# Placement of the first maxima transpose within the lead sequence that prepares the next batch's attention maxima

A Trainium2 kernel in raw Bass, reviewed for correctness before it was run.

## The reference

~~~python
import numpy as np
import jax
import jax.numpy as jnp
def _softmax(x, axis=-1):
    return jax.nn.softmax(x, axis=axis)
def _gelu(x):
    return jax.nn.gelu(x, approximate=True)
def _silu(x):
    return jax.nn.silu(x)
def _sigmoid(x):
    return jax.nn.sigmoid(x)
def _layernorm(x, axis=-1, eps=1e-05):
    m = jnp.mean(x, axis=axis, keepdims=True)
    v = jnp.var(x, axis=axis, keepdims=True)
    return (x - m) / jnp.sqrt(v + eps)
def _scatter_add(tgt, idx, src, axis=0):
    return tgt.at[idx].add(src)
def _segment_sum(src, seg, n):
    return jax.ops.segment_sum(src, seg, n)
kernel_name = 'mk_seq_preln_d1_jaxref_r8_98aaf1'
def setup_inputs(seed: int=0):
    np.random.seed(seed)
    _w = jnp.asarray
    def _L0_attn_setup():
        import jax, jax.numpy as jnp
        import numpy as np
        N_HEAD = 16
        L_PARAM = 2
        def _build_sets(T, Lp):
            sets = []
            L = 2 ** Lp
            while L <= T:
                for i in range(T // L):
                    sets.append((i * L, (i + 1) * L - 1))
                L *= 2
            return np.asarray(sets, dtype=np.int32)
        def _get_slice(x_cum, l_idx, r_idx):
            r = x_cum[:, :, r_idx, :]
            l = x_cum[:, :, l_idx - 1, :] * (l_idx >= 1)[None, None, :, None]
            return r - l
        key = jax.random.key(seed)
        k1, k2, k3 = jax.random.split(key, 3)
        B, T, C = (2, 256, 128)
        x = jax.random.normal(k1, (B, T, C), dtype=jnp.float32)
        W_attn = jax.random.normal(k2, (3 * C, C), dtype=jnp.float32) * 0.02
        W_proj = jax.random.normal(k3, (C, C), dtype=jnp.float32) * 0.02
        return {'x': x, 'W_attn': W_attn, 'W_proj': W_proj}
    _L0_attn_in = _L0_attn_setup()
    def _L0_ffn_setup():
        import jax, jax.numpy as jnp
        import numpy as np
        HIDDEN = 128
        MOE_INTER = 64
        SHARED_INTER = 256
        N_EXPERTS = 32
        TOP_K = 6
        N_GROUP = 8
        TOPK_GROUP = 4
        ROUTED_SCALE = 2.5
        def _relu2(x):
            return jnp.square(jax.nn.relu(x))
        def _router(x, gate_w, e_bias):
            T = x.shape[0]
            logits = x.astype(jnp.float32) @ gate_w.astype(jnp.float32).T
            scores = jax.nn.sigmoid(logits)
            sc = scores + e_bias[None, :]
            g = sc.reshape(T, N_GROUP, N_EXPERTS // N_GROUP)
            group_scores = jax.lax.top_k(g, 2)[0].sum(-1)
            group_idx = jax.lax.top_k(group_scores, TOPK_GROUP)[1]
            group_mask = jnp.zeros_like(group_scores).at[jnp.arange(T)[:, None], group_idx].set(1.0)
            score_mask = jnp.repeat(group_mask, N_EXPERTS // N_GROUP, axis=1)
            masked = jnp.where(score_mask > 0, sc, 0.0)
            topk_idx = jax.lax.stop_gradient(jax.lax.top_k(masked, TOP_K)[1])
            topk_w = jnp.take_along_axis(scores, topk_idx, axis=1)
            topk_w = topk_w / (topk_w.sum(-1, keepdims=True) + 1e-20)
            topk_w = topk_w * ROUTED_SCALE
            return (topk_idx, topk_w)
        if __name__ == '__main__':
            out = reference(**setup_inputs())
            print(out.shape, out.dtype)
        key = jax.random.key(seed)
        ks = jax.random.split(key, 6)
        s = 0.02
        return {'hidden_states': jax.random.normal(ks[0], (2, 128, HIDDEN), jnp.float32), 'gate_w': jax.random.normal(ks[1], (N_EXPERTS, HIDDEN), jnp.float32) * s, 'e_bias': jnp.zeros((N_EXPERTS,), jnp.float32), 'up_w': jax.random.normal(ks[2], (N_EXPERTS, MOE_INTER, HIDDEN), jnp.float32) * s, 'down_w': jax.random.normal(ks[3], (N_EXPERTS, HIDDEN, MOE_INTER), jnp.float32) * s, 'shared_up_w': jax.random.normal(ks[4], (SHARED_INTER, HIDDEN), jnp.float32) * s, 'shared_down_w': jax.random.normal(ks[5], (HIDDEN, SHARED_INTER), jnp.float32) * s}
    _L0_ffn_in = _L0_ffn_setup()
    _d = {'L0_attn_x': _L0_attn_in['x'], 'L0_attn_W_attn': _L0_attn_in['W_attn'], 'L0_attn_W_proj': _L0_attn_in['W_proj'], 'L0_ffn_gate_w': _L0_ffn_in['gate_w'], 'L0_ffn_e_bias': _L0_ffn_in['e_bias'], 'L0_ffn_up_w': _L0_ffn_in['up_w'], 'L0_ffn_down_w': _L0_ffn_in['down_w'], 'L0_ffn_shared_up_w': _L0_ffn_in['shared_up_w'], 'L0_ffn_shared_down_w': _L0_ffn_in['shared_down_w']}
    _x0 = _d['L0_attn_x']
    _d['L0_attn_x'] = jax.random.normal(jax.random.fold_in(jax.random.key(seed), 1), (4, 1024, 128), dtype=_x0.dtype)
    del _x0
    return _d
def reference(L0_attn_x, L0_attn_W_attn, L0_attn_W_proj, L0_ffn_gate_w, L0_ffn_e_bias, L0_ffn_up_w, L0_ffn_down_w, L0_ffn_shared_up_w, L0_ffn_shared_down_w):
    def _L0_attn_ref(x, W_attn, W_proj):
        import jax, jax.numpy as jnp
        import numpy as np
        N_HEAD = 16
        L_PARAM = 2
        def _build_sets(T, Lp):
            sets = []
            L = 2 ** Lp
            while L <= T:
                for i in range(T // L):
                    sets.append((i * L, (i + 1) * L - 1))
                L *= 2
            return np.asarray(sets, dtype=np.int32)
        def _get_slice(x_cum, l_idx, r_idx):
            r = x_cum[:, :, r_idx, :]
            l = x_cum[:, :, l_idx - 1, :] * (l_idx >= 1)[None, None, :, None]
            return r - l
        B, T, C = x.shape
        nh, hs = (N_HEAD, C // N_HEAD)
        scale = 1.0 / np.sqrt(hs).astype(np.float32)
        qkv = x @ W_attn.T
        q, k, v = jnp.split(qkv, 3, axis=2)
        q = q.reshape(B, T, nh, hs).transpose(0, 2, 1, 3)
        k = k.reshape(B, T, nh, hs).transpose(0, 2, 1, 3)
        v = v.reshape(B, T, nh, hs).transpose(0, 2, 1, 3)
        k_cum = jnp.cumsum(k, axis=2)
        v_cum = jnp.cumsum(v, axis=2)
        sets = _build_sets(T, L_PARAM)
        l_idx = jnp.asarray(sets[:, 0])
        r_idx = jnp.asarray(sets[:, 1])
        K = _get_slice(k_cum, l_idx, r_idx)
        V = _get_slice(v_cum, l_idx, r_idx)
        t = jnp.arange(T)
        mask = t[:, None] >= r_idx[None, :]
        att_logits = jnp.einsum('bhtd,bhsd->bhts', q, K) * scale
        att_logits = jnp.where(mask[None, None], att_logits, -jnp.inf)
        Lmin = 2 ** L_PARAM
        tail_len = t % Lmin + 1
        l_tail = t - tail_len + 1
        K_tail = _get_slice(k_cum, l_tail, t)
        V_tail = _get_slice(v_cum, l_tail, t)
        att_tail = jnp.sum(q * K_tail, axis=-1) * scale
        logits = jnp.concatenate([att_logits, att_tail[..., None]], axis=-1)
        att = jax.nn.softmax(logits, axis=-1)
        out = jnp.einsum('bhts,bhsd->bhtd', att[..., :-1], V) + att[..., -1:] * V_tail
        out = out.transpose(0, 2, 1, 3).reshape(B, T, C)
        return out @ W_proj.T
    def _L0_ffn_ref(hidden_states, gate_w, e_bias, up_w, down_w, shared_up_w, shared_down_w):
        import jax, jax.numpy as jnp
        import numpy as np
        HIDDEN = 128
        MOE_INTER = 64
        SHARED_INTER = 256
        N_EXPERTS = 32
        TOP_K = 6
        N_GROUP = 8
        TOPK_GROUP = 4
        ROUTED_SCALE = 2.5
        def _relu2(x):
            return jnp.square(jax.nn.relu(x))
        def _router(x, gate_w, e_bias):
            T = x.shape[0]
            logits = x.astype(jnp.float32) @ gate_w.astype(jnp.float32).T
            scores = jax.nn.sigmoid(logits)
            sc = scores + e_bias[None, :]
            g = sc.reshape(T, N_GROUP, N_EXPERTS // N_GROUP)
            group_scores = jax.lax.top_k(g, 2)[0].sum(-1)
            group_idx = jax.lax.top_k(group_scores, TOPK_GROUP)[1]
            group_mask = jnp.zeros_like(group_scores).at[jnp.arange(T)[:, None], group_idx].set(1.0)
            score_mask = jnp.repeat(group_mask, N_EXPERTS // N_GROUP, axis=1)
            masked = jnp.where(score_mask > 0, sc, 0.0)
            topk_idx = jax.lax.stop_gradient(jax.lax.top_k(masked, TOP_K)[1])
            topk_w = jnp.take_along_axis(scores, topk_idx, axis=1)
            topk_w = topk_w / (topk_w.sum(-1, keepdims=True) + 1e-20)
            topk_w = topk_w * ROUTED_SCALE
            return (topk_idx, topk_w)
        if __name__ == '__main__':
            out = reference(**setup_inputs())
            print(out.shape, out.dtype)
        B, S, H = hidden_states.shape
        x = hidden_states.reshape(-1, H)
        T = x.shape[0]
        topk_idx, topk_w = _router(x, gate_w, e_bias)
        combine = jnp.zeros((T, N_EXPERTS), topk_w.dtype).at[jnp.arange(T)[:, None], topk_idx].add(topk_w)
        h = _relu2(jnp.einsum('th,eih->tei', x, up_w))
        h = h * combine[:, :, None]
        moe_out = jnp.einsum('tei,ehi->th', h, down_w)
        shared = _relu2(x @ shared_up_w.T) @ shared_down_w.T
        return (moe_out + shared).reshape(B, S, H)
    x = L0_attn_x
    x = x + _L0_attn_ref(_layernorm(x, axis=-1), L0_attn_W_attn, L0_attn_W_proj)
    x = x + _L0_ffn_ref(_layernorm(x, axis=-1), L0_ffn_gate_w, L0_ffn_e_bias, L0_ffn_up_w, L0_ffn_down_w, L0_ffn_shared_up_w, L0_ffn_shared_down_w)
    return x
_drawn_inputs = setup_inputs
def setup_inputs(seed=0):
    import zlib
    import numpy as np
    out = dict(_drawn_inputs(seed))
    spreads = {'L0_ffn_e_bias': (0.0, 0.76)}
    factors = {'L0_ffn_gate_w': 7.769,
     'L0_ffn_up_w': 6.093,
     'L0_ffn_down_w': 5.543,
     'L0_ffn_shared_up_w': 3.059,
     'L0_ffn_shared_down_w': 2.778}
    for name, (base, spread) in spreads.items():
        noise = np.random.default_rng([zlib.crc32(name.encode()), seed]).standard_normal(out[name].shape)
        drawn = base * np.exp(spread * noise) if base else spread * noise
        out[name] = jnp.asarray(drawn.astype(out[name].dtype))
    for name, factor in factors.items():
        out[name] = (out[name] * factor).astype(out[name].dtype)
    return out
~~~

## The kernel before

This version passed the check below.

Parts that the change does not touch are left out, as marked.

~~~python
import concourse.bass as bass
from concourse import mybir
from contextlib import ExitStack
import math
B, T, C = 4, 1024, 128
P = 128
NT = T // P
NH, HS = 16, 8
G, NG = 4, 4
NE, TOPK, NGRP, TOPG = 32, 6, 8, 4
GE = NE // NGRP
ROUTED_SCALE = 2.5
NCH = (NE * 64 + 256) // P
SCALE = 1.0 / float(HS) ** 0.5
BIG = 1e30
BLK = 64
NS = NT * BLK
WIN = 512
N_STAIR = 2 * (P // 4)
PART_PAIRS = [(0, 0), (0, 1), (1, 0), (1, 1), (0, 2), (2, 0)]
N_CONST = 3
HALF = 64
NPAIR = NH // 2
ROW_CONST = len(PART_PAIRS) * HS
K_RAW = ROW_CONST + N_CONST
K_SUB = K_RAW + 3
NW, WT = T // WIN, WIN // P
MAX_UNITS = [[((3,), 0, 2), ((2,), 0, 2), ((1, 0), 0, 2)],
             [((i,), q, 1) for i in (7, 6, 5, 4) for q in range(2)]]
def regions(w, n):
    tiles, _, nq = MAX_UNITS[w][n]
    out, at = [], 0
    for i in tiles:
        out.append((i, at, BLK * (i + 1)))
        at += BLK * (i + 1) * nq
    return out, at
EXP_UNITS, PV_STEPS = [[], []], [[], []]
for _w in range(NW):
    for _c in range(2 * _w + 2):
        _full = _c < 2 * _w + 1
        _t0, _n = (_w * WIN, WIN) if _full else (_c * 2 * P, 2 * P)
        for _h in ((0, 2) if _full else (0,)):
            EXP_UNITS[_w].append((_c, _h, 2 if _full else 4, _t0, _n))
        PV_STEPS[_w].append((_c, _t0, _n, len(EXP_UNITS[_w])))
NPT = 4
def numbering(units):
    return (lambda w, g, n: w * NG * len(units[0]) + g * len(units[w]) + n), NG * (len(units[0]) + len(units[1]))
pos_max, MAXN = numbering(MAX_UNITS)
pos_exp, EXPN = numbering(EXP_UNITS)
pos_pv, PVN = numbering(PV_STEPS)
POST_STEPS = ["norm", "aT", "proj", "stats", "apply", "xT", "logits", "score", "pairs", "groups", "experts",
              "weights", "parts", "cT"]
UNITS = NW * NCH
LAG = 3
Y0_AT = NCH + LAG + 3
CHUNKS = [16, 17] + list(range(16))
POST_AT = {v: [step] for v, step in zip((0, 2, 3, 4, 5, 7, 8, 9, 10, 11, 12, 13, 14, 16), POST_STEPS)}
PREP_AT = {15: ["ln_stats"], 17: ["ln_apply0"], 18: ["ln_apply1"], 19: ["f0", "f1"], 20: ["f4", "f5"], 21: ["tails_k", "f2"],
           22: ["sums_k", "f3", "f6"], 23: ["ksplit", "f7"], 24: ["qsplit0", "tails_v"], 25: ["qsplit1"], 26: ["prod", "sums_v"],
           27: ["f11"], 29: ["f8", "f9", "f10"]}
PREP_ALL = [st for u in sorted(PREP_AT) for st in PREP_AT[u]]
FILL_ORDER = [st for st in PREP_ALL if st[0] == "f"]
FILLS = len(FILL_ORDER)
fill_no = {st: n for n, st in enumerate(FILL_ORDER)}
LEAD_GROUPS = 2
LEAD = []
for _g in range(LEAD_GROUPS):
    LEAD += [("max", 0, _g, n) for n in range(len(MAX_UNITS[0]))] + [("mfin", 0, _g, 0)]
    if _g == 1:
        LEAD.insert(len(LEAD) - 4, ("mT", 0, 0, 0))
LEAD_FROM = 34
LEAD_AT = {}
for _n, _ev in enumerate(LEAD):
    LEAD_AT.setdefault(LEAD_FROM + _n * 6 // len(LEAD), []).append(_ev)
FFN_SLOTS = max(UNITS + LAG, max(LEAD_AT) + 1)
POST_TIME = {"norm": (0, 3.4, 0.4), "aT": (0.9, 0.6, 0), "proj": (1.3, 0.8, 0.8), "stats": (0, 2.8, 1.6), "apply": (0, 1.1, 1.1),
             "xT": (0.9, 1.3, 0.7), "logits": (0.4, 0.3, 0), "score": (0, 1.2, 1.2), "pairs": (0, 1.3, 1.3),
             "groups": (0, 1.7, 1.7), "experts": (0, 1.7, 1.7), "weights": (0, 0.5, 0.5), "parts": (0, 2.5, 0), "cT": (0.3, 0.6, 0)}
MISC_STEPS = ("aT", "proj", "xT", "logits", "cT")
EAGER = 0.0
POST_GAP = 1.2
SPAN, SHARE = 3.4, 0.45
FIRST = 12
PASS = 512 / 2400
FULL_POST = {"aT": 0.43, "proj": 0.85, "xT": 0.43, "logits": 0.2, "cT": 0.2}
def full_rows(kind, w, n):
    if kind == "pv":
        return 4 * PASS * PV_STEPS[w][n][2] / 512
    if kind == "exp":
        c, _, nh, _, nt = EXP_UNITS[w][n]
        return PASS * 0.25 * 4
    if kind == "max":
        return PASS * 0.25 * 2 * regions(w, n)[1] / 512
    if kind == "oT":
        return 0.43
    return FULL_POST.get(n, 0.0) if kind == "post" else 0.0
FILLERS = {}
RING = []
def attention_order():
    order, done = [], {}
    col = 0.45e-3
    free = {"pe": 0.0, "dve": 0.0, "act": 0.0, "misc": 0.0}
    maxes = [(w, g, n) for w in range(NW) for g in range(NG) if w or g >= LEAD_GROUPS for n in range(len(MAX_UNITS[w]))]
    exps = [(w, g, n) for w in range(NW) for g in range(NG) for n in range(len(EXP_UNITS[w]))]
    steps = [(w, g, k) for w in range(NW) for g in range(NG) for k in range(len(PV_STEPS[w]))]
    rows = [(w, g) for w in range(NW) for g in range(NG)][1:]
    turns, post = [], list(POST_STEPS)
    for g in range(LEAD_GROUPS):
        done["mfin", 0, g] = 0.0
    done["rows", 0, 0] = 0.0
    ring = lambda: done[RING[-3]] if len(RING) >= 3 else 0.0
    last_post = 0.0
    streamed = []
    def warm(ev, start, pe):
        has = sum(f for at, f in streamed if at > start + pe - SPAN) + full_rows(ev[0], ev[1], ev[3])
        n = max(0, math.ceil((SHARE * SPAN - has) / PASS))
        n = min(n, 3) if streamed else FIRST
        if n:
            FILLERS[ev] = n
            streamed.extend((start + j * PASS, PASS) for j in range(1, n + 1))
        streamed.append((start + pe, full_rows(ev[0], ev[1], ev[3])))
        return n * PASS
    def run(ev, start, pe, eng, t):
        order.append(ev)
        if ev[0] in ("max", "exp", "oT"):
            start += warm(ev, start, pe)
        else:
            streamed.append((start + pe, full_rows(ev[0], ev[1], ev[3])))
        free["pe"] = start + pe
        if not eng:
            return free["pe"]
        free[eng] = max(free[eng], free["pe"] + 0.3) + t
        return free[eng]
    while maxes or exps or steps or rows or turns or post:
        now, found = free["pe"], []
        if rows and ("mfin",) + rows[0] in done:
            found.append((max(now, done[("mfin",) + rows[0]] + 0.3, free["misc"]), 0, "mT"))
        if turns:
            found.append((max(now, done[("oevac",) + turns[0]] + 0.2, free["misc"]), 1, "oT"))
        if maxes:
            found.append((max(now, ring() + 0.1), 3 if not RING or RING[-1][0] == "exp" else 5, "max"))
        if steps:
            w, g, k = steps[0]
            need = ("exp", pos_exp(w, g, PV_STEPS[w][k][3]) - 1)
            if need in done:
                before = done.get(("oevac",) + divmod(NG * w + g - 1, NG), 0.0) if k == 0 else 0.0
                found.append((max(now, done[need] + 0.1, before + 0.1), 2, "pv"))
        if exps:
            w, g, n = exps[0]
            k = pos_pv(w, g, [x[0] for x in PV_STEPS[w]].index(EXP_UNITS[w][n][0]))
            if ("rows", w, g) in done and (k < NPT or ("pv", k - NPT) in done):
                tile = done["pv", k - NPT] if k >= NPT else 0.0
                found.append((max(now, done["rows", w, g], ring() + 0.1, tile), 4, "exp"))
        if post and (0, NG - 1) not in turns and ("oT", 0, NG - 1) in done:
            step = post[0]
            ready = done["post"] if "post" in done else done["oT", 0, NG - 1]
            at = max(now, ready + 0.1, last_post + POST_GAP, free["misc"] if step in MISC_STEPS else 0.0)
            found.append((at, 2, "post"))
        start, _, kind = min(found)
        if kind == "mT":
            w, g = rows.pop(0)
            free["misc"] = run(("mT", w, g, 0), start, 0.15, "dve", 0.2)
            done["rows", w, g] = free["misc"] + 3.2
        elif kind == "oT":
            w, g = turns.pop(0)
            free["misc"] = done["oT", w, g] = run(("oT", w, g, 0), start, 0.6, "dve", 0.3)
        elif kind == "max":
            w, g, n = maxes.pop(0)
            rows_of, cols = regions(w, n)
            RING.append(("max", pos_max(w, g, n)))
            done[RING[-1]] = run(("max", w, g, n), start, 0.2 + cols * col, "dve", 0.15 * len(rows_of) + 2 * cols * 1.05e-3)
            if n == len(MAX_UNITS[w]) - 1:
                order.append(("mfin", w, g, 0))
                free["dve"] += 0.15
                done["mfin", w, g] = free["dve"] + 1.2
                if g == NG - 1:
                    order.append(("tail", w, 0, 0))
        elif kind == "pv":
            w, g, k = steps.pop(0)
            done["pv", pos_pv(w, g, k)] = run(("pv", w, g, k), start, PV_STEPS[w][k][2] * 2.0e-3 + 0.08, None, 0)
            if k == len(PV_STEPS[w]) - 1:
                order.append(("oevac", w, g, 0))
                free["act"] = max(free["act"], free["pe"] + 0.1) + 0.5
                done["oevac", w, g] = free["act"]
                turns.append((w, g))
        elif kind == "exp":
            w, g, n = exps.pop(0)
            RING.append(("exp", pos_exp(w, g, n)))
            done[RING[-1]] = run(("exp", w, g, n), start, 512 * col + (0.3 if EXP_UNITS[w][n][0] // 2 == w else 0.15), "act", 0.95)
        else:
            step = post.pop(0)
            pe, rest, dve = POST_TIME[step]
            order.append(("post", 0, 0, step))
            last_post = start
            streamed.append((start + pe, full_rows("post", 0, step)))
            if pe:
                free["pe"] = start + pe
                start = free["pe"]
            if dve:
                free["dve"] = max(free["dve"], start) + dve
                done["post"] = free["dve"] + rest - dve
            else:
                done["post"] = start + rest
            if step in MISC_STEPS:
                free["misc"] = done["post"]
    return order
ORDER = attention_order()
LEADN = LEAD_GROUPS * len(MAX_UNITS[0])
PLACE = {u: n % 3 for n, u in enumerate(RING)}
PLACE.update({("max", u): 2 for u in range(LEADN)})
BEHIND = dict(zip(RING[3:], RING))
BEHIND[RING[2]] = ("max", LEADN - 1)
def misc_order():
    uses = [("mT", 0, 0), ("yT", 1, 0)]
    for kind, w, g, n in ORDER:
        if kind in ("mT", "oT"):
            uses.append((kind, w, g))
        if kind == "post" and n in ("aT", "proj", "xT", "logits", "cT"):
            uses.append((n, 0, 0))
    for v in range(UNITS):
        uses += [(st, 1, 0) for st in POST_AT.get(v, []) if st in ("aT", "proj", "xT", "logits", "cT")]
        if v == Y0_AT:
            uses.append(("yT", 0, 0))
    return {u: n for n, u in enumerate(uses)}
MISC = misc_order()
MISCN = len(MISC)
class Chain:
    def __init__(self, eng, sem, per, spare):
        self.eng, self.sem, self.per, self.spare = eng, sem, per, spare
    def begin(self, b):
        self.b, self.n = b, 0
    def __call__(self, ins):
        self.n += 1
        ins.then_inc(self.sem, 1)
        self.eng.wait_ge(self.sem, self.b * self.per + self.n)
    def alone(self, ins):
        self(ins)
        self.eng.sem_inc(self.spare, 1)
    def end(self):
        assert self.n == self.per, (self.n, self.per)
def build(nc, x, w_qkv, w_proj, gate, e_bias, up, down, ident_c, head_sel_c, q_stair_c, k_stair_c,
          q_rows_c, k_rows_c, exp_sel_c, out):
    f32, bf16, f32r = mybir.dt.float32, mybir.dt.bfloat16, mybir.dt.float32r
    ALU, ACT, AX = mybir.AluOpType, mybir.ActivationFunctionType, mybir.AxisListType
    ctx = ExitStack()
    with ctx:
        def sb(name, shape, dt=f32):
            return ctx.enter_context(nc.sbuf_tensor(name, shape, dt))
        def sem(name):
            return ctx.enter_context(nc.semaphore(name))
        wqkv = sb("wqkv", [P, 3 * C])
        wproj = sb("wproj", [P, C])
        wgate = sb("wgate", [P, NE])
        WGH, WGL = sb("WGH", [P, NE], f32r), sb("WGL", [P, NE], f32r)
        WUH, WUL = sb("WUH", [P, NCH * P], f32r), sb("WUL", [P, NCH * P], f32r)
        bias = sb("bias", [P, NE])
        wdown = sb("wdown", [P, NCH, C])
        ident = sb("ident", [P, P])
        identb = sb("identb", [P, P], bf16)
        dense = sb("dense", [P, WIN], bf16)
        head_sel = sb("head_sel", [P, NH])
        exp_sel = sb("exp_sel", [3 * NE, 16, P], bf16)
        X = sb("X", [P, NT, C])
        stats = sb("stats", [P, NT, 6])
        mv = sb("mv", [P, NT, 2])
        var = sb("var", [P, NT])
        neg_half = sb("neg_half", [P, NT])
        zeros = sb("zeros", [P, WT * NE])
        rstd = sb("rstd", [P, NT])
        XN = sb("XN", [P, NT, C])
        XNT = sb("XNT", [P, T])
        QT = sb("QT", [P, T])
        TAIL = sb("TAIL", [P, 2, T // 4, 4])
        SUMS = sb("SUMS", [P, 2, NT, BLK])
# ... lines 275 to 278 left out
        PROD = XNT
        QA = sb("QA", [P, NW, NPAIR, WIN], bf16)
        KA = sb("KA", [P, NPAIR, NS], bf16)
        QS = sb("QS", [P, 2 * P], bf16)
        KS = sb("KS", [P, 2 * BLK], bf16)
        VA = sb("VA", [P, NS // P, NH, 32])
        VTL = sb("VTL", [P, NT, C])
        TLG = sb("TLG", [P, NT, NH])
        MXR = sb("MXR", [P, NG, NT, 2, 2])
        MALL = sb("MALL", [P, NG, NW, G, WT])
        mrem = sb("mrem", [P, 2, 2, WT])
        MS = sb("MS", [P, 2, 2, 3, 2, WT], bf16)
        MB = sb("MB", [3 * G * WT, P], bf16)
        PT = sb("PT", [P, NPT, G, WIN])
        OS = sb("OS", [P, WIN])
        ATT = sb("ATT", [P, NT, NH, HS + 1])
        TD = sb("TD", [P, NT, NH])
        ET = sb("ET", [P, NT, NH])
        VW = sb("VW", [P, NT, C])
        DEN = sb("DEN", [P, NT, NH])
        AO = VW
        X1 = sb("X1", [P, NT, C])
        XH, XL = sb("XH", [P, T], f32r), sb("XL", [P, T], f32r)
        ATTT = XNT
        SCO = sb("SCO", [P, NT, NE])
        SCB = sb("SCB", [P, NT, NE])
# ... lines 305 to 311 left out
        WSEL = sb("WSEL", [P, NT, NE])
        wsum = sb("wsum", [P, NT])
        wrem = sb("wrem", [P, NT, NE])
        CP = sb("CP", [P, NT, 3, NE], bf16)
        CT = sb("CT", [3 * NE, T], bf16)
        R, V, H = (PT[:, n, 0:4, :] for n in range(3))
        OT = PT[:, 3, 0:2, :]
        wup = PT[:, 0:2, :, :].rearrange("p a h t -> p (a h t)")[:, 0:NCH * P]
        Y = sb("Y", [P, 2, 4, C])
        ring = ctx.enter_context(nc.psum_tensor("ring", [P, 6, WIN], f32))
        st, mx = ring[:, 0:4, :], ring[:, 4:6, :]
        om = ctx.enter_context(nc.psum_tensor("om", [P, 2, WIN], f32))
        misc, opsum = om[:, 0, :], om[:, 1, :]
        Qd = nc.dram_tensor("q_parts", [NW, 3, 2, HS, NPAIR, WIN], bf16, kind="Internal").ap()
        Kd = nc.dram_tensor("k_parts", [3, 2, HS, NPAIR, NS], bf16, kind="Internal").ap()
# ... lines 327 to 361 left out
        N_FIRST, N_OTHER = 3, 6
        N_PART = 2 * len(PART_PAIRS)
# ... lines 364 to 476 left out
        def _(pool):
# ... lines 478 to 497 left out
            def split_maxima(b, w, g):
# ... lines 499 to 501 left out
                if NG * w + g >= 2:
                    filled(pool, b, ("mT",) + divmod(NG * w + g - 2, NG))
                M = MALL[:, g, w, :, :].rearrange("p (q e) i -> p e q i", e=2)
                none = zeros[:, 0:G * WT].rearrange("p (e q i) -> p e q i", e=2, q=2)
# ... lines 506 to 578 left out
            for step in PREP_ALL:
                prep_step(0, step)
            lead_maxima(0, LEAD)
            batches(pool, body)
        @block.scalar
        def _(act):
# ... lines 585 to 624 left out
            def attend(b):
                for kind, w, g, n in ORDER:
# ... lines 627 to 636 left out
                    elif kind == "oevac":
                        act.wait_ge(s_pv, b * PVN + pos_pv(w, g, len(PV_STEPS[w]) - 1) + 1)
                        if (w, g) != (0, 0):
                            filled(act, b, ("oT", w, g - 1) if g else ("oT", w - 1, NG - 1))
# ... lines 641 to 677 left out
        def _(pe):
# ... lines 679 to 757 left out
            def max_unit(b, w, g, n):
# ... lines 759 to 780 left out
                for k, (i, at, ns) in enumerate(parts):
                    for q in range(nq):
                        for e in range(2):
                            r, pair = HALF * e, 2 * g + q0 + q
                            ins = pe.matmul(bank[:, e, at + ns * q:at + ns * q + ns],
                                            QA[r:r + K_RAW, w, pair, P * (i % WT):P * (i % WT) + P],
                                            KA[r:r + K_RAW, pair, 0:ns], start=False,
                                            stop=(k == len(parts) - 1 and q == nq - 1), skip_group_check=True)
                ins.then_inc(s_maxin, 1)
            def maxima_transpose(b, w, g):
                use_misc(b, ("mT", w, g))
                pe.wait_ge(s_msplit, (b * NW + w) * NG + g + 1)
                pe.sem_inc(s_spare, 1)
                pe.transpose(misc.bitcast(bf16)[0:3 * G * WT, 0:P], MS[:, g % 2, :, :, :, :].rearrange("p e a q i -> p (e a q i)"),
                             identb[:, :]).then_inc(s_mfill, 1)
            def attend(b):
                for kind, w, g, n in ORDER:
                    if kind == "max":
                        max_unit(b, w, g, n)
                    elif kind == "mT":
                        maxima_transpose(b, w, g)
                    elif kind == "exp":
# ... lines 803 to 856 left out
            def ffn(b, last):
                routed = 0
                for v in range(FFN_SLOTS):
# ... lines 860 to 901 left out
                    if not last:
                        for kind, w, g, n in LEAD_AT.get(v, []):
                            if kind == "max":
                                max_unit(b + 1, w, g, n)
                            elif kind == "mT":
                                maxima_transpose(b + 1, w, g)
                y_transpose(b, 1, last)
# ... lines 909 to 912 left out
            pe.wait_ge(s_stair, 16 * 10)
            for kind, w, g, n in LEAD:
                if kind == "max":
                    max_unit(0, w, g, n)
                elif kind == "mT":
                    maxima_transpose(0, w, g)
            pe.sem_inc(s_mfill, 1)
# ... lines 920 to 924 left out
        def _(dve):
# ... lines 926 to 943 left out
            def prep_step(p, step, first):
# ... lines 945 to 956 left out
                elif step == "ksplit":
                    if not first:
                        dve.wait_ge(s_kd, 48 * p)
                    K = SUMS[:, 0, :, :].rearrange("p i s -> p (i s)")
# ... lines 961 to 979 left out
            def max_event(b, kind, w, g, n):
                if kind == "max":
# ... lines 982 to 987 left out
                    ins.then_inc(s_maxed, 1)
                elif kind == "mT":
                    filled(dve, b, ("mT", w, g))
                    if (w, g) != (0, 0):
                        dve.wait_ge(s_mrow, ((b * NW + w) * NG + g) * 32)
# ... lines 993 to 995 left out
                elif kind == "mfin":
                    t = slice(WT * w, WT * w + WT)
                    dve.wait_ge(s_maxed, b * MAXN + pos_max(w, g, len(MAX_UNITS[w]) - 1) + 1)
                    dve.tensor_tensor(MALL[:, g, w, :, :].rearrange("p (q e) i -> p e q i", e=2),
                                      MXR[:, g, t, :, :].rearrange("p i e q -> p e q i"),
                                      TLG[:, t, G * g:G * g + G].rearrange("p i (q e) -> p e q i", e=2), ALU.max).then_inc(s_mall, 1)
            def attend(b):
                for kind, w, g, n in ORDER:
                    if kind in ("max", "mfin", "mT"):
                        max_event(b, kind, w, g, n)
                    elif kind == "tail":
# ... lines 1007 to 1136 left out
            for hi, lo, full in ((WUH, WUL, wup), (WGH, WGL, wgate[:, :])):
                dve.tensor_tensor(lo[:, :], full, hi[:, :].bitcast(f32), ALU.subtract).then_inc(s_wsplit, 1)
            for ev in LEAD:
                max_event(0, *ev)
            dve.sem_inc(s_mfree, 1)
# ... lines 1142 to 1146 left out
_INS = ["x", "w_qkv", "w_proj", "gate", "e_bias", "up", "down", "ident", "head_sel", "q_stair", "k_stair",
# ... lines 1148 to 1187 left out
def kernel(**inputs):
# ... lines 1189 to 1195 left out
    for name in _INS:
        a = _np.ascontiguousarray(laid[name])
        arrays[f"in_{name}_dram"] = a
        args.append(nc.dram_tensor(f"in_{name}_dram", a.shape, _mybir.dt.from_np(a.dtype), kind="ExternalInput").ap())
    args.append(nc.dram_tensor("out_0_dram", (B, T, C), _mybir.dt.float32, kind="ExternalOutput").ap())
# ... lines 1201 to 1204 left out
~~~

## The change

Before a batch's attention starts, a lead sequence computes the score maxima of the first two head groups and transposes the first group's split maxima into rows for the exponent pass. The change moves that transpose later, between the second and third maxima units of group 1. The Pool engine then has two more units of time to split the maxima before TensorE needs them. The same list drives the prologue for batch 0 and the last FFN slots for each following batch.

~~~diff
--- before.py
+++ after.py
@@ -66,9 +66,9 @@
 LEAD = []
 for _g in range(LEAD_GROUPS):
     LEAD += [("max", 0, _g, n) for n in range(len(MAX_UNITS[0]))] + [("mfin", 0, _g, 0)]
     if _g == 1:
-        LEAD.insert(len(LEAD) - 4, ("mT", 0, 0, 0))
+        LEAD.insert(len(LEAD) - 2, ("mT", 0, 0, 0))
 LEAD_FROM = 34
 LEAD_AT = {}
 for _n, _ev in enumerate(LEAD):
     LEAD_AT.setdefault(LEAD_FROM + _n * 6 // len(LEAD), []).append(_ev)
~~~

## The check

The check is the build for the chip, then a run in the instruction-level simulator with its race detector on. The run must end, and the outputs must be finite and agree with the reference within bounds. The ways it can end:

A. it passes
B. a data race: two accesses to the same memory (SBUF, PSUM or DRAM) that nothing orders, a PSUM bank conflict among them
C. a semaphore race: a wait that different increments can meet, or an increment or clear that is not ordered with a wait and can change what the wait sees
D. deadlock or hang: instructions wait on each other for ever, whether the build finds the cycle, the simulator stops, or the run times out
E. NaN or inf turns up in an output or on the way
F. wrong values: finite, but they differ from the reference by more than the check allows
G. a read of memory that was never written or still holds another tile's data, or an access out of bounds
H. the build refuses the kernel: no space, an operand or instruction that the hardware rules do not allow, or a check of the builder such as low-precision accumulation
I. the chip stops the program with an error

## The review, before the run

**New order.** `LEAD` has eight entries when the insert runs, so the index moves from 4 to 6. The sequence becomes max00, max01, max02, mfin0, max10, max11, **mT**, max12, mfin1. In the FFN, `LEAD_FROM + _n * 6 // len(LEAD)` puts max10 in slot 36, max11 in 37, mT and max12 in 38. The two mfin stay in 36 and 39. `FFN_SLOTS` is still 40.

**Checked and found safe**
- Deadlock: DVE reaches mT after evacuating max11. PE's transpose needs `s_msplit` 1, which Pool raises after mfin0. PE's max12 needs only max11's evacuation. No cycle appears in the visible code.
- `MS[:, g % 2]`: group 0 uses half 0 and group 1 uses half 1. mfin1 still follows the transpose, so `s_msplit` cannot reach 2 early.
- `MB`: DVE still waits on `s_mrow` before each later overwrite, and skips this only for (0, 0) under `if (w, g) != (0, 0)`, as before.
- Maxima bank: every lead unit has place 2, and the order of the max units is unchanged. `BEHIND[RING[2]]` still names the last lead unit.
- QA rows: max units read `QA[r:r + K_RAW]`, while the row DMA should fill only the three rows above.
- `misc` in later batches: mT at slot 38 still precedes `y_transpose(b, 1, last)`, which matches `MISC` (mT 0, yT 1). The real yT goes through the misc bank's hand-over, so its fill follows the evacuation of mT.
- Shapes, dtypes, arithmetic and storage are unchanged.

**Least trusted: `s_mfill` in the prologue.** Batch 0 has no preceding yT, so PE stands in for it with `pe.sem_inc(s_mfill, 1)` after the `LEAD` loop. DVE's mT event calls `filled(dve, b, ("mT", w, g))`. `MISC` puts that use at position 0, so the wait should be `s_mfill >= 1`. Two increments can raise the count to 1: the transpose's `.then_inc(s_mfill, 1)` and the bare `sem_inc`.

In the old order, DVE passed the mT wait before it evacuated max10. PE's max11 reuses the bank and needs that evacuation. PE therefore could not reach the `sem_inc` until DVE's wait was over. That chain closed the race.

In the new order, only max12 stands between the transpose and the `sem_inc`. It waits for DVE's evacuation of **max11**, and DVE does that before its mT wait. Nothing on PE now waits for anything DVE does after that wait, nor for the transpose's completion.

The transpose increments when it completes. A bare semaphore increment is a sequencer operation. The Trainium skill's PSUM page says such an increment may fire while an earlier matmul is still in flight and is no completion signal. Matmuls finishing in program order does not help, because max12's matmuls are issued and not waited for. `s_mfill` can thus reach 1 through the stand-in, and DVE could copy `misc` before the transpose lands.

DVE's stand-in, `dve.sem_inc(s_mfree, 1)`, is better placed. mfin1 first waits on `s_maxed` from max12, which completes after the mT copy. The next visible use of `misc` is position 2, which needs both increments.

**What could save it.** If the detector treats a PE `sem_inc` as ordered behind earlier PE completions, the transpose always supplies the first count. The run then passes, since the simulated values would normally be right. The kernel's `Chain` class, which waits on an engine's own completions, suggests that issue order is not taken as completion order. A data race on `misc` would be a consequence of the same hole, but the ambiguous wait is the more direct report.

Chances: A 0.33, B 0.06, C 0.52, D 0.05, E 0.01, F 0.01, G 0.01, H 0.01, I 0.00

Forecast: C

## The result

The version failed with a semaphore race.

~~~text
SemaphoreRace: PE (I-2041) increments semaphore 115:misc_filled from 1 to 2 and is not ordered after DVE (I-4822)'s wait for it >= 1, which can be met by PE (I-2027) (incremented it to 1) and also by this update: on hardware the wait may pass after either.
~~~

## The repair

A later version passed the same check. Against the failing version:

~~~diff
--- before.py
+++ after.py
@@ -61,19 +61,19 @@
 PREP_ALL = [st for u in sorted(PREP_AT) for st in PREP_AT[u]]
 FILL_ORDER = [st for st in PREP_ALL if st[0] == "f"]
 FILLS = len(FILL_ORDER)
 fill_no = {st: n for n, st in enumerate(FILL_ORDER)}
 LEAD_GROUPS = 2
 LEAD = []
 for _g in range(LEAD_GROUPS):
     LEAD += [("max", 0, _g, n) for n in range(len(MAX_UNITS[0]))] + [("mfin", 0, _g, 0)]
     if _g == 1:
-        LEAD.insert(len(LEAD) - 2, ("mT", 0, 0, 0))
+        LEAD.insert(len(LEAD) - 3, ("mT", 0, 0, 0))
 LEAD_FROM = 34
 LEAD_AT = {}
 for _n, _ev in enumerate(LEAD):
     LEAD_AT.setdefault(LEAD_FROM + _n * 6 // len(LEAD), []).append(_ev)
 FFN_SLOTS = max(UNITS + LAG, max(LEAD_AT) + 1)
 POST_TIME = {"norm": (0, 3.4, 0.4), "aT": (0.9, 0.6, 0), "proj": (1.3, 0.8, 0.8), "stats": (0, 2.8, 1.6), "apply": (0, 1.1, 1.1),
              "xT": (0.9, 1.3, 0.7), "logits": (0.4, 0.3, 0), "score": (0, 1.2, 1.2), "pairs": (0, 1.3, 1.3),
              "groups": (0, 1.7, 1.7), "experts": (0, 1.7, 1.7), "weights": (0, 0.5, 0.5), "parts": (0, 2.5, 0), "cT": (0.3, 0.6, 0)}
 MISC_STEPS = ("aT", "proj", "xT", "logits", "cT")
~~~

## Why

**The two increments.** In the prologue, TensorE raises `s_mfill` twice. The first increment is on the transpose in `maxima_transpose`, which ends in `.then_inc(s_mfill, 1)`. The second is the bare `pe.sem_inc(s_mfill, 1)` after the `LEAD` loop. The second stands in for the `("yT", 1, 0)` use of the misc bank, for which batch 0 has no earlier batch.

`misc_order` puts `("mT", 0, 0)` at position 0. DVE's `filled(dve, b, ("mT", w, g))` therefore waits for 1, as the message says. Either increment alone raises the count from 0 to 1.

The message calls the semaphore `misc_filled`; the declaration that would tie that name to `s_mfill` is left out, but the message fits this pair. PE I-2027, which raised the count to 1, is the transpose. I-2041, from 1 to 2, is the stand-in, the next visible increment of `s_mfill` on PE.

**What used to order them.** All lead maxima units have place 2 (`PLACE.update(...)`), so each must wait for DVE to evacuate the one before. That wait lies in lines left out of `max_unit`, and is inferred. The list has eight entries when `LEAD.insert` runs, so the index fixes how many units follow `mT`:

- **Index 4 (passed).** The order is mT, max10, max11, max12. DVE passes its mT wait and then evacuates max10. PE's max11 needs that evacuation, so the stand-in comes after DVE's wait.
- **Index 6 (failed).** The order is max10, max11, mT, max12. PE's max12 needs only the evacuation of max11, which DVE does before its mT wait. After the transpose PE waits for nothing that DVE does behind that wait. The stand-in is therefore not ordered after the wait, and both increments can meet it.
- **Index 5 (repair, passed).** The order is max10, mT, max11, max12. DVE passes its mT wait, then evacuates max11 and raises `s_maxed`. PE's max12 waits for that, and the stand-in follows max12.

For this chain to hold, at least two maxima units must follow `mT`. The first gives DVE something to evacuate after its wait, and the second makes PE wait for that evacuation.

**The repair.** Its only changed line is the insert index, `len(LEAD) - 3` in place of `len(LEAD) - 2`. It cures the fault and does not merely silence the check. The stand-in cannot fire until DVE's wait is over, so only the transpose's own completion can meet that wait. The cure still rests on the length of the list, since nothing at the `sem_inc` states the need.

**Not settled.** The run does not show whether the checker would also have reported a data race on `misc` once past this error. It does not say why the checker lets the stand-in reach the wait first. Sequencer issue running ahead of the transpose's completion is the likely reason, but the message names only the missing order against the wait. The later batches did not produce the first report. There the real `y_transpose` takes the place of the stand-in, and its hand-over code is mostly left out.

## On a chip

It could do harm: the Trainium skill's PSUM page says a sequencer-only increment can fire while earlier matmuls are still in flight, so DVE might copy `misc` before the transpose has landed, and get stale rows or a bank collision. This rests on that page, the visible code and the inferred wait in `max_unit`. No chip run is shown, and how likely the timing is remains unknown.

## The review in hindsight

The review forecast C and named the semaphore, the wait value and both increments that the message reports. The deciding step was to follow the chain in both orders: "It waits for DVE's evacuation of **max11**, and DVE does that before its mT wait." Comparing what the maxima units after the transpose wait for before and after the move showed that the order had been a by-product of the bank's reuse.

One statement was firmer than the text allowed. "Nothing on PE now waits for anything DVE does after that wait" depends on `max_unit`, whose waits are left out. The run bore it out.

Its escape route was that the detector might order a PE `sem_inc` behind earlier PE completions. The message gives no such credit, and speaks of order against the wait.

## What to carry to other kernels

When an event moves within a schedule, find every bare increment that stands in for a missing first trip, and ask what keeps it behind each wait that it could meet. Trace the chain through the other engine: the wait, something that engine does after it, and a wait for that on the incrementing engine before it increments. Where the chain comes only from buffer reuse, count how many uses still follow the moved event; here two were enough and one was not.
